# Demodulated linear residual followed by a tanh recurrence residual, in 32-step blocks

A Trainium2 kernel in raw Bass, and a series of changes to it. Each change is traced through the code, then its result is given.

The kernel splits 512 time steps into 16 blocks of 32 and keeps features on partitions, as two halves of 128. For each block the tensor engine transposes x and forms the modulated linear product and the input product; the vector engine turns these into `x2_next` and seeds the PSUM banks `z[half][parity]` with input plus bias. In every step the tensor engine accumulates `wh_sb` times a window of seven states from `h_t` onto those banks, and the scalar engine applies Tanh and writes the new state back to `h_t`. Work for the next block is placed at fixed steps between the recurrent matmuls, beside zero matmuls that fill the gaps. Each engine runs its own stream, and counted semaphores such as `z_ready`, `h_ready`, `z_seeded` and `x2_ready` order every exchange.

## The reference

~~~python
import numpy as np
import jax
import jax.numpy as jnp
def _softmax(x, axis=-1):
    return jax.nn.softmax(x, axis=axis)
def _gelu(x):
    return jax.nn.gelu(x, approximate=True)
def _silu(x):
    return jax.nn.silu(x)
def _sigmoid(x):
    return jax.nn.sigmoid(x)
def _layernorm(x, axis=-1, eps=1e-05):
    m = jnp.mean(x, axis=axis, keepdims=True)
    v = jnp.var(x, axis=axis, keepdims=True)
    return (x - m) / jnp.sqrt(v + eps)
def _scatter_add(tgt, idx, src, axis=0):
    return tgt.at[idx].add(src)
def _segment_sum(src, seg, n):
    return jax.ops.segment_sum(src, seg, n)
kernel_name = 'mk_cond_resid_d2_seqx_r4_fd4b69'
def setup_inputs(seed: int=0):
    np.random.seed(seed)
    _w = jnp.asarray
    def _rec_inputs():
        import jax
        import jax.numpy as jnp
        _rk = jax.random.key(seed)
        x = -0.000125 + 0.9999 * jax.random.normal(jax.random.fold_in(_rk, 1), (4, 512, 256), jnp.float32)
        _lenS = 512 - jax.random.randint(jax.random.fold_in(_rk, 7), (4,), 0, max(1, 512 // 4) + 1, jnp.int32)
        _lenS2 = 512 - jax.random.randint(jax.random.fold_in(_rk, 8), (4,), 0, max(1, 512 // 4) + 1, jnp.int32)
        cond_1024 = 0.00513981 + 1.0024 * jax.random.normal(jax.random.fold_in(_rk, 11), (4, 256), jnp.float32)
        return (x, cond_1024)
    x, cond_1024 = _rec_inputs()
    def _L0_cond_setup():
        import jax, jax.numpy as jnp
        import numpy as np
        IN_FEATURES = 256
        OUT_FEATURES = 256
        BATCH = 32
        SEQ = 256
        EPS = 1e-08
        key = jax.random.key(seed)
        k1, k2, k3 = jax.random.split(key, 3)
        Efou = jax.random.normal(k1, (BATCH, SEQ, IN_FEATURES), dtype=jnp.float32)
        y = jax.random.normal(k2, (BATCH, IN_FEATURES), dtype=jnp.float32)
        weight = jax.random.normal(k3, (IN_FEATURES, OUT_FEATURES), dtype=jnp.float32)
        return {'Efou': Efou, 'y': y, 'weight': weight}
    _L0_cond_all = _L0_cond_setup()
    _L0_cond_in = {k: v for k, v in _L0_cond_all.items() if k in ('weight',)}
    del _L0_cond_all
    def _L1_cond_setup():
        import jax, jax.numpy as jnp
        import numpy as np
        N, T, D, H = (128, 128, 256, 256)
        key = jax.random.key(seed)
        k1, k2, k3, k4 = jax.random.split(key, 4)
        x = jax.random.normal(k1, (N, T, D), dtype=jnp.float32)
        h0 = jax.random.normal(k2, (N, H), dtype=jnp.float32)
        Wx = jax.random.normal(k3, (D, H), dtype=jnp.float32) / np.sqrt(D)
        Wh = jax.random.normal(k4, (H, H), dtype=jnp.float32) / np.sqrt(H)
        b = jnp.zeros((H,), dtype=jnp.float32)
        return {'x': x, 'h0': h0, 'Wx': Wx, 'Wh': Wh, 'b': b}
    _L1_cond_all = _L1_cond_setup()
    _L1_cond_in = {k: v for k, v in _L1_cond_all.items() if k in ('Wx', 'Wh', 'b')}
    del _L1_cond_all
    return {'x': x, 'cond_1024': cond_1024, 'L0_cond_weight': _L0_cond_in['weight'], 'L1_cond_Wx': _L1_cond_in['Wx'], 'L1_cond_Wh': _L1_cond_in['Wh'], 'L1_cond_b': _L1_cond_in['b']}
def reference(x, cond_1024, L0_cond_weight, L1_cond_Wx, L1_cond_Wh, L1_cond_b):
    import jax
    import jax.numpy as jnp
    def _L0_cond_ref(Efou, y, weight):
        import jax, jax.numpy as jnp
        import numpy as np
        IN_FEATURES = 256
        OUT_FEATURES = 256
        BATCH = 32
        SEQ = 256
        EPS = 1e-08
        scale = 1.0 / np.sqrt(np.float32(weight.shape[0]))
        ys = y * scale
        d = jax.lax.rsqrt(jnp.einsum('bi,io->bo', ys * ys, weight * weight) + EPS)
        out = jnp.einsum('bsi,io->bso', Efou * ys[:, None, :], weight) * d[:, None, :]
        return out
    def _L1_cond_ref(x, h0, Wx, Wh, b):
        import jax, jax.numpy as jnp
        import numpy as np
        N, T, D, H = (128, 128, 256, 256)
        xp = jnp.einsum('ntd,dh->nth', x, Wx) + b
        def step(prev_h, xp_t):
            next_h = jnp.tanh(xp_t + prev_h @ Wh)
            return (next_h, next_h)
        _, hs = jax.lax.scan(step, h0, jnp.swapaxes(xp, 0, 1))
        return jnp.swapaxes(hs, 0, 1)
    x = x + _L0_cond_ref(x, cond_1024, L0_cond_weight)
    x = x + _L1_cond_ref(x, cond_1024, L1_cond_Wx, L1_cond_Wh, L1_cond_b)
    return x
_drawn_inputs = setup_inputs
def setup_inputs(seed=0):
    import zlib
    import numpy as np
    out = dict(_drawn_inputs(seed))
    spreads = {'L1_cond_b': (0.0, 0.1)}
    factors = {}
    for name, (base, spread) in spreads.items():
        noise = np.random.default_rng([zlib.crc32(name.encode()), seed]).standard_normal(out[name].shape)
        drawn = base * np.exp(spread * noise) if base else spread * noise
        out[name] = jnp.asarray(drawn.astype(out[name].dtype))
    for name, factor in factors.items():
        out[name] = (out[name] * factor).astype(out[name].dtype)
    return out
~~~

## The kernel

This version passes the check below.

~~~python
from contextlib import ExitStack
import concourse.bass as bass
from concourse import mybir
F32 = mybir.dt.float32
BF16 = mybir.dt.bfloat16
ALU = mybir.AluOpType
ACT = mybir.ActivationFunctionType
P = 128
Q = 32
QUADS = P // Q
BANK = 512
EPS = 1e-8
DMA = 16
WINDOW = 7
FILL_EVEN, FILL_ODD, FILL_PIECE, FILL_TRANSPOSES = 640, 352, 32, 96
X_TRANSPOSE = 0
X_COPY = 1
LINEAR = (4, 6, 8, 10)
OUT_TRANSPOSE = 14
OUT_COPY, OUT_FREE = 15, 30
INPUT = (16, 18, 20, 22)
SEED_TAIL = (1, 2)
SEED_HEAD = (27, 28)
def build_cond_residual_rnn(nc, x, cond, w0, wx, wh, bias, out):
    B, T, D = x.shape
    HALVES = D // P
    L = P // B
    BLOCKS = T // L
    HL = L // 2
    PAD = (WINDOW - 1) * B
    SLOTS = L // 2
    assert HALVES == 2 and D == HALVES * P and T == BLOCKS * L and L % 4 == 0 and BLOCKS >= 4
    assert SEED_HEAD[0] // 2 + 1 - (WINDOW - 1) >= SLOTS // 2
    ctx = ExitStack()
    with ctx:
        def sb(name, shape, dtype=F32):
            return ctx.enter_context(nc.sbuf_tensor(name, shape, dtype))
        def bank(name):
            return ctx.enter_context(nc.psum_tensor(name, [P, BANK], F32))
        def sem(name):
            return ctx.enter_context(nc.semaphore(name))
        w0_sb = sb("w0_sb", [P, HALVES, D])
        wx_sb = sb("wx_sb", [P, HALVES, D])
        wh_sb = sb("wh_sb", [P, HALVES, D])
        w0_sq = sb("w0_sq", [P, HALVES, D])
        bias_rows = sb("bias_rows", [HALVES, P])
        bias_t = sb("bias_t", [P, HALVES])
        ident = sb("ident", [P, P])
        zeros = sb("zeros", [P, BANK], BF16)
        cond_rows = sb("cond_rows", [B, D])
        ys = sb("ys", [P, HALVES, B])
        ys_sq = sb("ys_sq", [P, HALVES, B])
        energy = sb("energy", [P, HALVES, B])
        minus_half = sb("minus_half", [P, HALVES, B])
        demod = sb("demod", [P, HALVES, B])
        tanh_probe = sb("tanh_probe", [1, 1])
        x_rows = sb("x_rows", [P, 2, D])
        x_t = sb("x_t", [P, HALVES, B, L])
        xs_t = sb("xs_t", [P, HALVES, B, L])
        lin_t = sb("lin_t", [P, HALVES, B, L])
        x2_next = sb("x2_next", [P, HALVES, B, L])
        x2_now = sb("x2_now", [P, HALVES, B, L])
        h_t = sb("h_t", [P, HALVES, PAD + L * B])
        sum_t = sb("sum_t", [P, HALVES, B, L])
        out_rows = sb("out_rows", [P, D])
        z = [[bank(f"z{half}_{parity}") for parity in ("even", "odd")] for half in range(HALVES)]
        rows_ps = bank("rows_ps")
        lin_ps = bank("lin_ps")
        input_ps = bank("input_ps")
        idle_ps = bank("idle_ps")
        xt_ps, out_ps = rows_ps[:, 0:D], rows_ps[:, D:2 * D]
        cond_ps = lin_ps[:, 0:HALVES * B]
        bias_ps = lin_ps[:, HALVES * B:HALVES * (B + 1)]
        energy_ps = input_ps[:, 0:HALVES * B]
        cond_loaded = sem("cond_loaded")
        w0_loaded = sem("w0_loaded")
        wx_loaded = sem("wx_loaded")
        wh_loaded = sem("wh_loaded")
        bias_loaded = sem("bias_loaded")
        x_first_loaded = sem("x_first_loaded")
        x_loaded = sem("x_loaded")
        zeros_set = sem("zeros_set")
        h_padded = sem("h_padded")
        ident_zeroed = sem("ident_zeroed")
        ident_ready = sem("ident_ready")
        minus_half_set = sem("minus_half_set")
        tanh_loaded = sem("tanh_loaded")
        cond_transposed = sem("cond_transposed")
        bias_ready = sem("bias_ready")
        ys_ready = sem("ys_ready")
        ys_sq_ready = sem("ys_sq_ready")
        w0_sq_ready = sem("w0_sq_ready")
        energy_summed = sem("energy_summed")
        energy_ready = sem("energy_ready")
        demod_ready = sem("demod_ready")
        z_opened = sem("z_opened")
        z_ready = [sem("z0_ready"), sem("z1_ready")]
        h_ready = [sem("h0_ready"), sem("h1_ready")]
        z_seeded = sem("z_seeded")
        x_transposed = sem("x_transposed")
        x_t_ready = sem("x_t_ready")
        xs_ready = sem("xs_ready")
        lin_summed = sem("lin_summed")
        lin_ready = sem("lin_ready")
        x2_ready = sem("x2_ready")
        x2_kept = sem("x2_kept")
        input_summed = sem("input_summed")
        sum_ready = sem("sum_ready")
        out_transposed = sem("out_transposed")
        out_rows_ready = sem("out_rows_ready")
        out_stored = sem("out_stored")
        assert X_TRANSPOSE < LINEAR[0] and LINEAR[-1] < OUT_TRANSPOSE < INPUT[0] and INPUT[-1] < SEED_HEAD[0]
        def blocks(engine, block):
            block(0, True, False)
            with nc.Fori(1, BLOCKS - 1, engines=(engine.engine,), hint_back_edge=True) as i:
                block(i, False, False)
            block(BLOCKS - 1, False, True)
        def token_rows(dram, t0):
            return dram[:, bass.ds(t0, L), :]
        def split_rows(w):
            return w.rearrange("(k p) n -> p k n", p=P)
        block_ctx = ctx.enter_context(nc.Block())
        @block_ctx.sync
        def _(sp):
            sp.dma_start(cond_rows[:], cond).then_inc(cond_loaded, DMA)
            sp.dma_start(x_rows[:, 1, :], token_rows(x, 0)).then_inc(x_first_loaded, DMA)
            sp.dma_start(bias_rows[:], bias.rearrange("(h p) -> h p", p=P)).then_inc(bias_loaded, DMA)
            sp.dma_start(x_rows[:, 0, :], token_rows(x, L)).then_inc(x_loaded, DMA)
            def load(i):
                sp.wait_ge(x_transposed, i + 2)
                sp.dma_start(x_rows[:, 0, :], token_rows(x, (i + 2) * L)).then_inc(x_loaded, DMA)
            def store(i):
                sp.wait_ge(out_rows_ready, i + 1)
                sp.dma_start(token_rows(out, i * L), out_rows[:]).then_inc(out_stored, DMA)
            load(0)
            with sp.Fori(1, BLOCKS - 2) as i:
                load(i)
                store(i - 1)
            for i in range(BLOCKS - 3, BLOCKS):
                store(i)
            sp.wait_ge(out_stored, DMA * BLOCKS)
        @block_ctx.gpsimd
        def _(pool):
            nc.gpsimd.memset(ident[:], 0.0).then_inc(ident_zeroed, 1)
            nc.gpsimd.memset(minus_half[:], -0.5).then_inc(minus_half_set, 1)
            pool.wait_ge(ident_zeroed, 1)
            nc.gpsimd.affine_select(out=ident[:], in_=ident[:], compare_op=ALU.not_equal, fill=1.0,
                                    base=0, pattern=[[-1, P]], channel_multiplier=1).then_inc(ident_ready, 1)
            nc.gpsimd.memset(h_t[:, :, 0:PAD], 0.0).then_inc(h_padded, 1)
            nc.gpsimd.memset(h_t[:, :, (L - 1) * B:PAD + (L - 1) * B], 0.0).then_inc(h_padded, 1)
            pool.dma_start(wh_sb[:], split_rows(wh)).then_inc(wh_loaded, DMA)
            pool.wait_ge(minus_half_set, 1)
            pool.wait_ge(energy_ready, 1)
            nc.gpsimd.tensor_tensor(demod[:], energy[:], minus_half[:], ALU.pow).then_inc(demod_ready, 1)
        @block_ctx.tensor
        def _(pe):
            def stream_zeros(columns):
                while columns > 0:
                    n = min(columns, BANK)
                    nc.tensor.matmul(idle_ps[0:Q, 0:n], zeros[:, 0:Q], zeros[:, 0:n], start=True, stop=True,
                                     tile_position=(0, 0))
                    columns -= n
            def transpose_x(slot):
                for k in range(HALVES):
                    last = nc.tensor.transpose(xt_ps[:, k * P:(k + 1) * P], x_rows[:, slot, k * P:(k + 1) * P],
                                               ident[:])
                last.then_inc(x_transposed, 1)
            def transpose_out():
                for half in range(HALVES):
                    last = nc.tensor.transpose(out_ps[:, half * P:(half + 1) * P],
                                               sum_t[:, half].rearrange("p b t -> p (b t)"), ident[:])
                last.then_inc(out_transposed, 1)
            def by_tiles(dst, weights, half, moving, **flags):
                for q in range(QUADS):
                    at = half * P + Q * q
                    last = nc.tensor.matmul(dst[Q * q:Q * (q + 1), :], weights[:, at:at + Q], moving,
                                            tile_position=(0, Q * q), **flags)
                return last
            PIECES = [(half, k) for half in range(HALVES) for k in range(HALVES)]
            def piece_of_product(dst, weights, tokens, half, k):
                return by_tiles(dst[:, half * P:(half + 1) * P], weights[:, k], half,
                                tokens[:, k].rearrange("p b t -> p (b t)"), start=(k == 0), stop=(k == HALVES - 1))
            def whole_product(dst, weights, tokens):
                for half, k in PIECES:
                    last = piece_of_product(dst, weights, tokens, half, k)
                return last
            pe.wait_ge(zeros_set, 1)
            for half in range(HALVES):
                for parity in range(2):
                    for q in range(QUADS):
                        last = nc.tensor.matmul(z[half][parity][Q * q:Q * (q + 1), 0:PAD + SLOTS * B], zeros[:, 0:Q],
                                                zeros[:, 0:PAD + SLOTS * B], start=True, stop=True,
                                                tile_position=(0, Q * q))
            last.then_inc(z_opened, 1)
            stream_zeros(1280)
            pe.wait_ge(ident_ready, 1)
            pe.wait_ge(cond_loaded, DMA)
            for k in range(HALVES):
                last = nc.tensor.transpose(cond_ps[:, k * B:(k + 1) * B], cond_rows[:, k * P:(k + 1) * P],
                                           ident[0:B, 0:B])
            last.then_inc(cond_transposed, 1)
            stream_zeros(1408)
            pe.wait_ge(x_first_loaded, DMA)
            transpose_x(1)
            stream_zeros(640)
            pe.wait_ge(ys_sq_ready, 1)
            pe.wait_ge(w0_sq_ready, 1)
            for half in range(HALVES):
                for k in range(HALVES):
                    last = by_tiles(energy_ps[:, half * B:(half + 1) * B], w0_sq[:, k], half, ys_sq[:, k],
                                    start=(k == 0), stop=(k == HALVES - 1))
            last.then_inc(energy_summed, 1)
            pe.wait_ge(bias_loaded, DMA)
            nc.tensor.transpose(bias_ps, bias_rows[:], ident[0:HALVES, 0:HALVES]).then_inc(cond_transposed, 1)
            stream_zeros(512)
            pe.wait_ge(bias_ready, 1)
            pe.wait_ge(xs_ready, 1)
            whole_product(lin_ps, w0_sb, xs_t).then_inc(lin_summed, 1)
            stream_zeros(6144)
            pe.wait_ge(wx_loaded, DMA)
            pe.wait_ge(x2_ready, 1)
            whole_product(input_ps, wx_sb, x2_next).then_inc(input_summed, 1)
            pe.wait_ge(wh_loaded, DMA)
            pe.wait_ge(h_padded, 2)
            stream_zeros(1536)
            pe.wait_ge(z_seeded, 2)
            ORDERS = ([(0, 0), (0, 1), (1, 0), (1, 1)], [(0, 0), (1, 0), (0, 1), (1, 1)])
            def block(i, first, last_block):
                for s in range(L):
                    if s in (SEED_TAIL[0] + 1, SEED_TAIL[1] + 1):
                        pe.wait_ge(z_seeded, 4 * i + 3 + SEED_TAIL.index(s - 1))
                    if not last_block and s in (SEED_HEAD[0] + 1, SEED_HEAD[1] + 1):
                        pe.wait_ge(z_seeded, 4 * i + 5 + SEED_HEAD.index(s - 1))
                    h_end = PAD + B * ((s - 1) % L + 1)
                    z_end = PAD + B * (s // 2 + 1)
                    waited = set()
                    for k, half in ORDERS[s % 2]:
                        if k not in waited:
                            pe.wait_ge(h_ready[k], i * L + s + 1)
                            waited.add(k)
                        last = by_tiles(z[half][s % 2][:, z_end - WINDOW * B:z_end], wh_sb[:, k], half,
                                        h_t[:, k, h_end - WINDOW * B:h_end], start=False, stop=True,
                                        skip_group_check=True)
                        if k == HALVES - 1:
                            last.then_inc(z_ready[half], 1)
                    if last_block and s == L - 1:
                        continue
                    fill = FILL_EVEN if s % 2 == 0 else FILL_ODD
                    if not last_block:
                        if s == X_TRANSPOSE:
                            pe.wait_ge(x_loaded, DMA * (i + 1))
                            transpose_x(0)
                            fill = FILL_TRANSPOSES
                        if s == LINEAR[0]:
                            pe.wait_ge(xs_ready, i + 2)
                        if s == INPUT[0]:
                            pe.wait_ge(x2_ready, i + 2)
                        if s in LINEAR:
                            last = piece_of_product(lin_ps, w0_sb, xs_t, *PIECES[LINEAR.index(s)])
                            fill = FILL_PIECE
                        if s in INPUT:
                            last = piece_of_product(input_ps, wx_sb, x2_next, *PIECES[INPUT.index(s)])
                            fill = FILL_PIECE
                        if s == LINEAR[-1]:
                            last.then_inc(lin_summed, 1)
                        if s == INPUT[-1]:
                            last.then_inc(input_summed, 1)
                    if not first and s == OUT_TRANSPOSE:
                        pe.wait_ge(sum_ready, 2 * i)
                        transpose_out()
                        fill = FILL_TRANSPOSES
                    stream_zeros(fill)
            blocks(pe, block)
            pe.wait_ge(sum_ready, 2 * BLOCKS)
            transpose_out()
        @block_ctx.vector
        def _(dve):
            def cut(tile, lo, hi):
                return tile[:].rearrange("p h b t -> p (h b) t")[:, :, lo:hi]
            def per_column(tile):
                return tile[:].rearrange("p h (b o) -> p (h b) o", o=1).broadcast_to([P, HALVES * B, L])
            def scale_x(n):
                dve.wait_ge(x_t_ready, n)
                nc.vector.tensor_tensor(cut(xs_t, 0, L), cut(x_t, 0, L), per_column(ys), ALU.mult)\
                    .then_inc(xs_ready, 1)
            def make_x2(n):
                dve.wait_ge(lin_summed, n)
                product = lin_ps[:, 0:D].rearrange("p (c t) -> p c t", t=L)
                nc.vector.tensor_tensor(cut(lin_t, 0, L), product, per_column(demod), ALU.mult).then_inc(lin_ready, 1)
                dve.wait_ge(lin_ready, n)
                nc.vector.tensor_tensor(cut(x2_next, 0, L), cut(lin_t, 0, L), cut(x_t, 0, L), ALU.add)\
                    .then_inc(x2_ready, 1)
            def keep_x2(lo, hi):
                nc.vector.tensor_copy(cut(x2_now, lo, hi), cut(x2_next, lo, hi)).then_inc(x2_kept, 1)
            def add_out(lo, hi):
                for half in range(HALVES):
                    h = h_t[:, half, PAD + B * lo:PAD + B * hi].rearrange("p (t b) -> p b t", b=B)
                    last = nc.vector.tensor_tensor(sum_t[:, half, :, lo:hi], x2_now[:, half, :, lo:hi], h, ALU.add)
                last.then_inc(sum_ready, 1)
            def seed(parity, lo, hi):
                for half in range(HALVES):
                    src = input_ps[:, half * P:(half + 1) * P].rearrange("p (b u v) -> p v u b", b=B, v=2)
                    dst = z[half][parity][:, PAD + B * lo // 2:PAD + B * hi // 2].rearrange("p (u b) -> p u b", b=B)
                    last = nc.vector.tensor_scalar(dst, src[:, parity, lo // 2:hi // 2], bias_t[:, half:half + 1],
                                                   None, ALU.add)
                last.then_inc(z_seeded, 1)
            def states_written(count):
                for ready in h_ready:
                    dve.wait_ge(ready, count)
            nc.vector.memset(zeros[:], 0.0).then_inc(zeros_set, 1)
            dve.wait_ge(cond_transposed, 1)
            nc.vector.tensor_scalar(ys[:].rearrange("p h b -> p (h b)"), cond_ps, float(D) ** -0.5,
                                    None, ALU.mult).then_inc(ys_ready, 1)
            dve.wait_ge(ys_ready, 1)
            nc.vector.tensor_tensor(ys_sq[:], ys[:], ys[:], ALU.mult).then_inc(ys_sq_ready, 1)
            for half in range(HALVES):
                nc.vector.tensor_copy(h_t[:, half, PAD + B * (L - 1):PAD + B * L],
                                      cond_ps[:, half * B:(half + 1) * B]).then_inc(h_ready[half], 1)
            dve.wait_ge(w0_loaded, DMA)
            nc.vector.tensor_tensor(w0_sq[:], w0_sb[:], w0_sb[:], ALU.mult).then_inc(w0_sq_ready, 1)
            scale_x(1)
            dve.wait_ge(energy_summed, 1)
            nc.vector.tensor_scalar(energy[:].rearrange("p h b -> p (h b)"), energy_ps, EPS, None,
                                    ALU.add).then_inc(energy_ready, 1)
            dve.wait_ge(cond_transposed, 2)
            nc.vector.tensor_copy(bias_t[:], bias_ps).then_inc(bias_ready, 1)
            dve.wait_ge(demod_ready, 1)
            make_x2(1)
            dve.wait_ge(x2_ready, 1)
            keep_x2(0, HL)
            keep_x2(HL, L)
            dve.wait_ge(z_opened, 1)
            dve.wait_ge(input_summed, 1)
            dve.wait_ge(bias_ready, 1)
            for parity in range(2):
                seed(parity, 0, HL)
            def block(i, first, last_block):
                if not first:
                    states_written(i * L + 1)
                    dve.wait_ge(x2_kept, 2 * i + 1)
                    add_out(HL, L)
                for parity, s in enumerate(SEED_TAIL):
                    states_written(i * L + s + 1)
                    seed(parity, HL, L)
                if not first:
                    dve.wait_ge(sum_ready, 2 * i)
                    keep_x2(HL, L)
                if not last_block:
                    scale_x(i + 2)
                    dve.wait_ge(x2_kept, 2 * i + 2)
                    make_x2(i + 2)
                states_written(i * L + HL + 1)
                if not first:
                    dve.wait_ge(out_transposed, i)
                add_out(0, HL)
                if not last_block:
                    dve.wait_ge(x2_ready, i + 2)
                    dve.wait_ge(sum_ready, 2 * i + 1)
                    keep_x2(0, HL)
                    dve.wait_ge(input_summed, i + 2)
                    for parity, s in enumerate(SEED_HEAD):
                        states_written(i * L + s + 1)
                        seed(parity, 0, HL)
            blocks(dve, block)
            states_written(T + 1)
            dve.wait_ge(x2_kept, 2 * BLOCKS)
            add_out(HL, L)
        @block_ctx.scalar
        def _(act):
            act.dma_start(w0_sb[:], split_rows(w0)).then_inc(w0_loaded, DMA)
            act.dma_start(wx_sb[:], split_rows(wx)).then_inc(wx_loaded, DMA)
            act.wait_ge(minus_half_set, 1)
            nc.scalar.activation(tanh_probe[:], minus_half[0:1, 0, 0:1], ACT.Tanh).then_inc(tanh_loaded, 1)
            def copy_x(n):
                act.wait_ge(x_transposed, n)
                nc.scalar.copy(x_t[:].rearrange("p h b t -> p (h b t)"), xt_ps).then_inc(x_t_ready, 1)
            def copy_out(n):
                act.wait_ge(out_transposed, n)
                nc.scalar.copy(out_rows[:], out_ps).then_inc(out_rows_ready, 1)
            copy_x(1)
            def block(i, first, last_block):
                for s in range(L):
                    h_at, z_at = PAD + B * s, PAD + B * (s // 2)
                    for half in range(HALVES):
                        act.wait_ge(z_ready[half], i * L + s + 1)
                        nc.scalar.activation(h_t[:, half, h_at:h_at + B], z[half][s % 2][:, z_at:z_at + B],
                                             ACT.Tanh).then_inc(h_ready[half], 1)
                    if not last_block and s == X_COPY:
                        copy_x(i + 2)
                    if not first and s == OUT_COPY:
                        copy_out(i)
                    if not first and s == OUT_FREE:
                        act.wait_ge(out_stored, DMA * i)
            blocks(act, block)
            copy_out(BLOCKS)
_INS = ["x", "cond_1024", "L0_cond_weight", "L1_cond_Wx", "L1_cond_Wh", "L1_cond_b"]
_OUTS = [((4, 512, 256), "float32")]
def kernel(**inputs):
    import numpy as _np
    import concourse.bacc as _bacc
    from concourse import mybir as _mybir
    from concourse.bass_utils import run_bass_kernel_spmd as _run
    nc = _bacc.Bacc("TRN2", target_bir_lowering=False, num_devices=1)
    arrays, args = {}, []
    for name in _INS:
        a = _np.ascontiguousarray(inputs[name])
        arrays[f"in_{name}_dram"] = a
        args.append(nc.dram_tensor(f"in_{name}_dram", a.shape, _mybir.dt.from_np(a.dtype), kind="ExternalInput").ap())
    for i, (shape, dtype) in enumerate(_OUTS):
        dt = _mybir.dt.from_np(_np.dtype(dtype))
        args.append(nc.dram_tensor(f"out_{i}_dram", shape, dt, kind="ExternalOutput").ap())
    build_cond_residual_rnn(nc, *args)
    r = _run(nc, [arrays], core_ids=[0])
    return r.results[0]["out_0_dram"]
~~~

## The check

Each version is built for the chip and then run in the instruction-level simulator with its race detector on. The run must end, and the outputs must be finite and agree with the reference within bounds. A version can fail by a data race (a PSUM bank conflict among them), a semaphore race, a deadlock, NaN or inf, wrong values, a read of memory that it has not written, or a refusal by the build. The simulator fills memory that was never written with NaN and refuses most reads of bytes that still belong to an earlier tile.

## Change 1, to the kernel above

~~~diff
--- before.py
+++ after.py
@@ -12,7 +12,7 @@
 EPS = 1e-8
 DMA = 16
 WINDOW = 7
-FILL_EVEN, FILL_ODD, FILL_PIECE, FILL_TRANSPOSES = 640, 352, 32, 96
+FILL_EVEN, FILL_ODD, FILL_PIECE, FILL_TRANSPOSES = 640,352,32,96
 X_TRANSPOSE = 0
 X_COPY = 1
 LINEAR = (4, 6, 8, 10)
@@ -43,7 +43,6 @@
         wx_sb = sb("wx_sb", [P, HALVES, D])
         wh_sb = sb("wh_sb", [P, HALVES, D])
         w0_sq = sb("w0_sq", [P, HALVES, D])
-        bias_rows = sb("bias_rows", [HALVES, P])
         bias_t = sb("bias_t", [P, HALVES])
         ident = sb("ident", [P, P])
         zeros = sb("zeros", [P, BANK], BF16)
@@ -70,7 +69,6 @@
         idle_ps = bank("idle_ps")
         xt_ps, out_ps = rows_ps[:, 0:D], rows_ps[:, D:2 * D]
         cond_ps = lin_ps[:, 0:HALVES * B]
-        bias_ps = lin_ps[:, HALVES * B:HALVES * (B + 1)]
         energy_ps = input_ps[:, 0:HALVES * B]
         cond_loaded = sem("cond_loaded")
         w0_loaded = sem("w0_loaded")
@@ -86,7 +84,6 @@
         minus_half_set = sem("minus_half_set")
         tanh_loaded = sem("tanh_loaded")
         cond_transposed = sem("cond_transposed")
-        bias_ready = sem("bias_ready")
         ys_ready = sem("ys_ready")
         ys_sq_ready = sem("ys_sq_ready")
         w0_sq_ready = sem("w0_sq_ready")
@@ -124,7 +121,7 @@
         def _(sp):
             sp.dma_start(cond_rows[:], cond).then_inc(cond_loaded, DMA)
             sp.dma_start(x_rows[:, 1, :], token_rows(x, 0)).then_inc(x_first_loaded, DMA)
-            sp.dma_start(bias_rows[:], bias.rearrange("(h p) -> h p", p=P)).then_inc(bias_loaded, DMA)
+            sp.dma_start(bias_t[:].rearrange("p (h o) -> p h o", o=1), bias.rearrange("(h p o) -> p h o", p=P, o=1)).then_inc(bias_loaded, DMA)
             sp.dma_start(x_rows[:, 0, :], token_rows(x, L)).then_inc(x_loaded, DMA)
             def load(i):
                 sp.wait_ge(x_transposed, i + 2)
@@ -181,8 +178,11 @@
                 return by_tiles(dst[:, half * P:(half + 1) * P], weights[:, k], half,
                                 tokens[:, k].rearrange("p b t -> p (b t)"), start=(k == 0), stop=(k == HALVES - 1))
             def whole_product(dst, weights, tokens):
-                for half, k in PIECES:
-                    last = piece_of_product(dst, weights, tokens, half, k)
+                for half in range(HALVES):
+                    for k in range(HALVES):
+                        last = nc.tensor.matmul(dst[:, half * P:(half + 1) * P], weights[:, k, half * P:(half + 1) * P],
+                                                tokens[:, k].rearrange("p b t -> p (b t)"),
+                                                start=(k == 0), stop=(k == HALVES - 1))
                 return last
             pe.wait_ge(zeros_set, 1)
             for half in range(HALVES):
@@ -202,31 +202,29 @@
             stream_zeros(1408)
             pe.wait_ge(x_first_loaded, DMA)
             transpose_x(1)
-            stream_zeros(640)
+            stream_zeros(0)
             pe.wait_ge(ys_sq_ready, 1)
             pe.wait_ge(w0_sq_ready, 1)
             for half in range(HALVES):
                 for k in range(HALVES):
-                    last = by_tiles(energy_ps[:, half * B:(half + 1) * B], w0_sq[:, k], half, ys_sq[:, k],
-                                    start=(k == 0), stop=(k == HALVES - 1))
+                    last = nc.tensor.matmul(energy_ps[:, half * B:(half + 1) * B], w0_sq[:, k, half * P:(half + 1) * P],
+                                            ys_sq[:, k], start=(k == 0), stop=(k == HALVES - 1))
             last.then_inc(energy_summed, 1)
-            pe.wait_ge(bias_loaded, DMA)
-            nc.tensor.transpose(bias_ps, bias_rows[:], ident[0:HALVES, 0:HALVES]).then_inc(cond_transposed, 1)
             stream_zeros(512)
-            pe.wait_ge(bias_ready, 1)
             pe.wait_ge(xs_ready, 1)
             whole_product(lin_ps, w0_sb, xs_t).then_inc(lin_summed, 1)
-            stream_zeros(6144)
+            stream_zeros(1024)
             pe.wait_ge(wx_loaded, DMA)
             pe.wait_ge(x2_ready, 1)
             whole_product(input_ps, wx_sb, x2_next).then_inc(input_summed, 1)
             pe.wait_ge(wh_loaded, DMA)
             pe.wait_ge(h_padded, 2)
-            stream_zeros(1536)
-            pe.wait_ge(z_seeded, 2)
+            stream_zeros(1024)
             ORDERS = ([(0, 0), (0, 1), (1, 0), (1, 1)], [(0, 0), (1, 0), (0, 1), (1, 1)])
             def block(i, first, last_block):
                 for s in range(L):
+                    if first and s < 2:
+                        pe.wait_ge(z_seeded, s + 1)
                     if s in (SEED_TAIL[0] + 1, SEED_TAIL[1] + 1):
                         pe.wait_ge(z_seeded, 4 * i + 3 + SEED_TAIL.index(s - 1))
                     if not last_block and s in (SEED_HEAD[0] + 1, SEED_HEAD[1] + 1):
@@ -322,8 +320,6 @@
             dve.wait_ge(energy_summed, 1)
             nc.vector.tensor_scalar(energy[:].rearrange("p h b -> p (h b)"), energy_ps, EPS, None,
                                     ALU.add).then_inc(energy_ready, 1)
-            dve.wait_ge(cond_transposed, 2)
-            nc.vector.tensor_copy(bias_t[:], bias_ps).then_inc(bias_ready, 1)
             dve.wait_ge(demod_ready, 1)
             make_x2(1)
             dve.wait_ge(x2_ready, 1)
@@ -331,7 +327,7 @@
             keep_x2(HL, L)
             dve.wait_ge(z_opened, 1)
             dve.wait_ge(input_summed, 1)
-            dve.wait_ge(bias_ready, 1)
+            dve.wait_ge(bias_loaded, DMA)
             for parity in range(2):
                 seed(parity, 0, HL)
             def block(i, first, last_block):
~~~

The change loads bias_t by a strided DMA in place of the transpose path, runs the prologue products as full-width matmuls, splits the z_seeded wait over the first two steps and shortens fills. Two things are to be checked: whether the DMA into bias_t builds and places each bias value where seed reads it, and whether the wait for z_seeded at s + 1 covers the seeds each step accumulates onto.

`seed` adds `bias_t[:, half:half + 1]` to output feature `half * 128 + p` on partition p, so `bias_t[p, h]` must hold bias element `h * 128 + p`. The view `"(h p o) -> p h o"` gives that placement, and `dve.wait_ge(bias_loaded, DMA)` stands before the first seed. On the DRAM side the view walks 128 elements of step 1 and then, for each partition, 2 elements of step 128; o has size 1 and moves nothing. The last dimension that moves is strided. The Trainium skill's page "DMA: Bandwidth & Descriptors" says such a pattern lowers to one descriptor per element. In raw Bass the build takes it only when the call or a context around it opts in; this `dma_start` passes no argument that does and stands in no such context.

`seed(0, 0, HL)` writes the columns of the even steps below HL in both even banks and brings `z_seeded` to 1; the odd seed brings it to 2. Step 0 accumulates into `z[half][0]` after 1 and step 1 into `z[half][1]` after 2, so that place holds. The kernel still stops at the build, while the sync engine's stream is being made.

Verdict: the build refuses it.

Result: the version was refused by the build.

~~~text
ValueError: Your last dimension for in_L1_cond_b_dram ap.ap=[[1, 128], [128, 2]] isn't contiguous! This results in O(n) DMAs for 1 element each. Fix or silence with `dma_start(..., allow_slow_non_contiguous=True)` or `with nc.allow_non_contiguous_dma(reason=...)`, which add [1, 1] padding
  line 408, in kernel: build_cond_residual_rnn(nc, *args)
  line 120, in build_cond_residual_rnn: @block_ctx.sync
  line 124, in _: sp.dma_start(bias_t[:].rearrange("p (h o) -> p h o", o=1), bias.rearrange("(h p o) -> p h o", p=P, o=1)).then_inc(bias_loaded, DMA)
~~~

## Change 2, to the kernel above

~~~diff
--- before.py
+++ after.py
@@ -181,8 +181,11 @@
                 return by_tiles(dst[:, half * P:(half + 1) * P], weights[:, k], half,
                                 tokens[:, k].rearrange("p b t -> p (b t)"), start=(k == 0), stop=(k == HALVES - 1))
             def whole_product(dst, weights, tokens):
-                for half, k in PIECES:
-                    last = piece_of_product(dst, weights, tokens, half, k)
+                for half in range(HALVES):
+                    for k in range(HALVES):
+                        last = nc.tensor.matmul(dst[:, half * P:(half + 1) * P], weights[:, k, half * P:(half + 1) * P],
+                                                tokens[:, k].rearrange("p b t -> p (b t)"),
+                                                start=(k == 0), stop=(k == HALVES - 1))
                 return last
             pe.wait_ge(zeros_set, 1)
             for half in range(HALVES):
~~~

The change makes whole_product issue one full-width matmul per half and k, in place of four 32-column matmuls through piece_of_product. Two things are to be checked: whether start=(k == 0) on the second half leaves the first half's finished sums in lin_ps and input_ps intact, and whether each slice of weights yields the same output partitions and columns as the four tiles.

`whole_product` issues (half 0, k 0), (0, 1), (1, 0), (1, 1). The third matmul has `start=True` in the bank that already holds the finished columns 0 to 127. The Trainium skill's page "PSUM — Partial Sum Buffer" states that such a matmul clears written-bits over the whole bank and the quadrants it writes, while bytes outside its output keep their data. The fourth matmul accumulates only at columns 128 to 255, whose bits the third has just set. The vector engine reads data, not bits, after `lin_summed` or `input_summed`, which the fourth matmul raises; matmuls complete in program order. The first half's sums stay intact.

Tile q took columns `half * P + Q * q` onward, 32 of them, and wrote partitions 32q to 32q+31. In `lhsT.T @ rhs`, column m of the 128-column slice yields partition m. With m = 32q + r both forms give partition m the weight column half·128 + 32q + r. The moving operand, its 128 columns, the contraction over 128 partitions and the `dst` columns are unchanged, so the products are equal.

Verdict: it passes the check.

Result: the version passed the check.

## Change 3, to the kernel above

~~~diff
--- before.py
+++ after.py
@@ -124,7 +124,7 @@
         def _(sp):
             sp.dma_start(cond_rows[:], cond).then_inc(cond_loaded, DMA)
             sp.dma_start(x_rows[:, 1, :], token_rows(x, 0)).then_inc(x_first_loaded, DMA)
-            sp.dma_start(bias_rows[:], bias.rearrange("(h p) -> h p", p=P)).then_inc(bias_loaded, DMA)
+            sp.dma_start(bias_t[:].rearrange("p (h o) -> p h o", o=1), bias.rearrange("(h p o) -> p h o", p=P, o=1)).then_inc(bias_loaded, DMA)
             sp.dma_start(x_rows[:, 0, :], token_rows(x, L)).then_inc(x_loaded, DMA)
             def load(i):
                 sp.wait_ge(x_transposed, i + 2)
~~~

The change points the DMA that increments bias_loaded at bias_t, through a rearranged view, instead of at bias_rows. Two things are to be checked: whether bias_rows has been written when the tensor engine transposes it into bias_ps, and whether the DMA and the vector engine's tensor_copy, both of which write bias_t, are ordered and leave the bias that seed needs.

The edited `dma_start` was the load of `bias_rows`; it now writes `bias_t` and still raises `bias_loaded` to 16. The tensor engine waits `pe.wait_ge(bias_loaded, DMA)` and then transposes `bias_rows[:]` into `bias_ps`. That wait now vouches for a different buffer, so the transpose would read rows that the load no longer fills.

The two writers of `bias_t` are ordered: the DMA raises `bias_loaded`, the transpose behind it takes `cond_transposed` to 2, and only then does `nc.vector.tensor_copy(bias_t[:], bias_ps)` run. The copy comes last and would replace the loaded bias with the transpose of unwritten rows, a fault in the values `seed` reads.

Neither point is reached in a run. The source view `"(h p o) -> p h o"` takes 128 elements of step 1 and then 2 elements of step 128 per partition, and the unit dimension o supplies no contiguous run. In raw Bass the build refuses a DMA whose last moving dimension is strided unless the call or a context around it allows it, and neither does here. Construction of the sync engine's stream ends there, before any instruction executes.

Verdict: the build refuses it.

Result: the version was refused by the build.

~~~text
ValueError: Your last dimension for in_L1_cond_b_dram ap.ap=[[1, 128], [128, 2]] isn't contiguous! This results in O(n) DMAs for 1 element each. Fix or silence with `dma_start(..., allow_slow_non_contiguous=True)` or `with nc.allow_non_contiguous_dma(reason=...)`, which add [1, 1] padding
  line 412, in kernel: build_cond_residual_rnn(nc, *args)
  line 123, in build_cond_residual_rnn: @block_ctx.sync
  line 127, in _: sp.dma_start(bias_t[:].rearrange("p (h o) -> p h o", o=1), bias.rearrange("(h p o) -> p h o", p=P, o=1)).then_inc(bias_loaded, DMA)
~~~

## Change 4, to the kernel above

~~~diff
--- before.py
+++ after.py
@@ -124,7 +124,7 @@
         def _(sp):
             sp.dma_start(cond_rows[:], cond).then_inc(cond_loaded, DMA)
             sp.dma_start(x_rows[:, 1, :], token_rows(x, 0)).then_inc(x_first_loaded, DMA)
-            sp.dma_start(bias_rows[:], bias.rearrange("(h p) -> h p", p=P)).then_inc(bias_loaded, DMA)
+            sp.dma_start(bias_t[:], bias.rearrange("(h p) -> p h", p=P), allow_slow_non_contiguous=True).then_inc(bias_loaded, DMA)
             sp.dma_start(x_rows[:, 0, :], token_rows(x, L)).then_inc(x_loaded, DMA)
             def load(i):
                 sp.wait_ge(x_transposed, i + 2)
@@ -136,8 +136,10 @@
             with sp.Fori(1, BLOCKS - 2) as i:
                 load(i)
                 store(i - 1)
-            for i in range(BLOCKS - 3, BLOCKS):
-                store(i)
+            store(BLOCKS - 3)
+            store(BLOCKS - 2)
+            sp.wait_ge(out_rows_ready, BLOCKS + 1)
+            sp.dma_start(token_rows(out, (BLOCKS - 1) * L), out_rows[:]).then_inc(out_stored, DMA)
             sp.wait_ge(out_stored, DMA * BLOCKS)
         @block_ctx.gpsimd
         def _(pool):
~~~

The change loads the bias into bias_t with allow_slow_non_contiguous=True and unrolls the last three stores, the final one waiting for out_rows_ready at BLOCKS + 1. Two things are to be checked: whether bias_rows has been written before its transpose into bias_ps, and whether the scalar engine's copy_out calls raise out_rows_ready to every count the sync engine waits for.

The edited `dma_start` fills `bias_t` and raises `bias_loaded` to 16; before the edit it filled `bias_rows`. In the prologue the tensor engine passes `pe.wait_ge(bias_loaded, DMA)` and transposes `bias_rows[:]`, two partitions of 128 values that were never written and so hold NaN. Each of the 128 by 2 outputs takes one of the 256 values of `bias_rows`, and each of those is NaN. All 256 elements of `bias_ps`, columns 8 and 9 of `lin_ps`, become NaN. The vector engine's `tensor_copy` into `bias_t`, ordered behind it by `cond_transposed`, would overwrite the loaded bias and pass the NaN to every seed.

`copy_out(i)` runs once in each of blocks 1 to 15, and `copy_out(BLOCKS)` once after them, so `out_rows_ready` ends at 16. The last store waits for `BLOCKS + 1`, which is 17, so the sync engine would wait forever there. That wait stands at the end of the run, whereas the bias transpose comes before block 0, so the NaN in `lin_ps` is met first.

Verdict: it produces NaN or inf.

Result: the version produced NaN or inf.

~~~text
NonfiniteError: lin_ps has 256 nan elements, 100%
~~~
